# A change to a kernel

A Trainium2 kernel in Tile. Each change is traced through the code before it is run; then its result is given, and at the end why.

## The inputs

From the reference program:

~~~python
kernel_name = 'mk_flamingo_gated_d1_seqx_r8_662c69'
~~~

The reference program's inputs, by name, type and shape:

~~~text
x: float32 [16, 128, 256]
ctx_2048: float32 [16, 128, 256]
g_xattn: float32 [1]
g_ffn: float32 [1]
L0_xattn_Wq: float32 [256, 256]
L0_xattn_bq: float32 [256]
L0_xattn_Wkv: float32 [256, 512]
L0_xattn_bkv: float32 [512]
L0_xattn_Wp: float32 [256, 256]
L0_xattn_bp: float32 [256]
L0_ffn_router_w: float32 [32, 256]
L0_ffn_expert_bias: float32 [32]
L0_ffn_gate_w: float32 [32, 128, 256]
L0_ffn_up_w: float32 [32, 128, 256]
L0_ffn_down_w: float32 [32, 256, 128]
L0_ffn_shared_gate_w: float32 [128, 256]
L0_ffn_shared_up_w: float32 [128, 256]
L0_ffn_shared_down_w: float32 [256, 128]
~~~

## The kernel

This version passes the check below. Parts that the changes do not touch are left out, as marked.

~~~python
import math
from collections import deque
from contextlib import ExitStack
import concourse.bass as bass
import concourse.tile as tile
from concourse import mybir
from concourse.bass import ds, ts
from concourse.masks import make_identity, make_upper_triangular
from concourse._compat import with_exitstack
F32 = mybir.dt.float32
BF16 = mybir.dt.bfloat16
F16 = mybir.dt.float16
U8 = mybir.dt.uint8
I8 = mybir.dt.int8
# ... lines 15 to 18 left out
AX = mybir.AxisListType
PSUM = bass.MemoryType.PSUM
DRAM = bass.MemoryType.DRAM
P = 128
T = 2048
D = 256
H = 16
HD = 16
E = 32
TOPK = 4
NQB = T // P
NKB = T // P
# ... lines 31 to 38 left out
NB = 512
GROUPS = [4, 4]
PER = 2
# ... lines 42 to 51 left out
SIZE_A = 1024
PIECES = (("m1", 0), ("m1", 256), ("m0", 256))
CUTS = ((0, (0, 512, 1024)), (2, (0, 512, 1024)))
EXP_CUTS = ((0, 1024), (0, 512, 1024))
N_CUTS = sum(len(c) - 1 for _, c in CUTS)
N_EXP = sum(len(c) - 1 for c in EXP_CUTS)
LAT = 0.2
# ... lines 59 to 66 left out
class Part:
    def __init__(
        self, pe=0.0, act=0.0, dve=0.0, pool=0.0, dma=0.0, wait=0.0, either=False, res=(), after=None, bank=None, busy=None, flow=False
    ):
        self.pe, self.act, self.dve, self.pool, self.dma = pe, act, dve, pool, dma
        self.wait, self.either, self.res, self.after, self.bank = wait, either, res, after, bank
        self.busy, self.flow = pe if busy is None else busy, flow
def on_pe(t, **kw):
    return Part(pe=t, res=("psum",), **kw)
def on_dve(t, **kw):
    return Part(dve=t, **kw)
def on_act(t, **kw):
    return Part(act=t, **kw)
def on_any(n=256, times=1, **kw):
    return Part(act=times * act_time(n), dve=times * dve_time(n), either=True, **kw)
def other(wait=0.0, **kw):
    return Part(wait=wait, **kw)
class Op:
    def __init__(self, key, engine, time, deps, emit, prev):
        self.key, self.engine, self.time, self.deps = key, engine, time, deps
        self.emit, self.prev = emit, prev
class Work:
    ENGINES = ("pe", "act", "dve")
    def __init__(self):
        self.tasks = []
        self.free = {}
        self.now = {e: 0.0 for e in self.ENGINES + ("pool", "dma")}
        self.queues = {e: deque() for e in self.ENGINES}
        self.pending, self.ends = {}, {}
        self.last = {}
        self.banks = {}
        self.budget = {e: 0.0 for e in self.ENGINES}
        self.pe_busy = 0.0
        self.alone = False
        self.engine = "act"
        self.current = None
# ... lines 103 to 126 left out
        self.now[o.engine] = start + o.time
        self.ends[o.key] = o.engine, start + o.time
# ... lines 129 to 131 left out
    def add(self, gen, rank, at=None):
        t = {"gen": gen, "part": None, "rank": rank, "bank": None, "ready": 0.0, "busy": False}
        if at is None:
            at = self.current["ready"] if self.current else max(self.now[e] for e in self.ENGINES)
        t["ready"] = at
        self.tasks.append(t)
        self.tasks.sort(key=lambda t: t["rank"])
        self.fetch(t)
        return t
# ... lines 141 to 152 left out
        if p.after is not None and p.after not in self.ends:
            return False
        return all(self.free.get(r) for r in p.res)
# ... lines 156 to 158 left out
    def begin(self, t):
        p = t["part"]
        at = t["ready"]
        if p.after is not None and p.after in self.ends:
            at = max(at, self.ends[p.after][1] + LAT)
        bank = p.bank or t["bank"]
        if p.pe:
            if "psum" in p.res:
                at = max(at, min(self.bank_free(b[0], "pe") for b in self.free["psum"]))
            elif bank:
                at = max(at, self.bank_free(bank, "pe"))
# ... lines 170 to 180 left out
    def do_part(self, t, start, e, n):
# ... lines 182 to 188 left out
        if p.pool:
            self.now["pool"] = end = max(self.now["pool"], end + LAT * bool(e)) + p.pool
        ready = end
        if p.dma:
            end = self.transfer(end, p.dma)
        bank = p.bank or t["bank"]
        t["ready"] = ready if p.flow else end + LAT
        self.fetch(t)
        bank = bank if e != "pe" or p.bank else t["bank"]
        if bank and e:
            self.banks[bank] = e, start + n
    def transfer(self, at, n):
        self.now["dma"] = max(self.now["dma"], at + 1.4) + n
        return self.now["dma"] + 1.0
# ... lines 203 to 205 left out
    def run(self):
        while self.tasks or self.pending:
            memo = {}
            best = None
            heads = {}
            for e, q in self.queues.items():
                if q:
                    o = q[0]
                    heads[e] = start = self.op_start(o, memo)
                    if not any(d in self.pending for d in o.deps):
                        if best is None or start - 0.05 < best[0]:
                            best = start - 0.05, o, start, None, 0.0, 0.0
            for t in self.tasks:
                if not self.able(t):
                    continue
                start, e, n = self.begin(t)
                late = max(0.0, start + n - heads[e]) if e in heads else 0.0
                if late > 0.05 and late > self.budget[e]:
                    continue
                key = start - 0.2 + 0.03 * t["rank"]
                if best is None or key < best[0]:
                    best = key, t, start, e, n, late
            _, what, start, e, n, late = best
            if isinstance(what, Op):
                self.do_op(what, start)
            else:
                if late > 0.05:
                    self.budget[e] -= late
                self.do_part(what, start, e, n)
    def step(self, t):
        if not self.able(t):
            t = next(
                o for o in self.tasks
# ... lines 239 to 241 left out
    def finish(self, t):
        while t in self.tasks:
            self.step(t)
@with_exitstack
def flamingo_kernel(
    ctx: ExitStack,
    tc: tile.TileContext,
    x: bass.AP,
    ctx_t: bass.AP,
    g_xattn: bass.AP,
    g_ffn: bass.AP,
    wq: bass.AP,
    bq: bass.AP,
    wkv: bass.AP,
    bk: bass.AP,
    bv: bass.AP,
    wp: bass.AP,
    bp: bass.AP,
    router_t: bass.AP,
    expert_bias: bass.AP,
    experts: bass.AP,
    out: bass.AP,
):
    nc = tc.nc
    def pool(name, bufs, **kw):
        return ctx.enter_context(tc.tile_pool(name=name, bufs=bufs, **kw))
# ... lines 268 to 280 stand in the diff
    wordp = pool("wordp", N_WORDS)
    qk = pool("qk", 1)
    small = pool("small", 3)
    xs = pool("xs", 1)
# ... lines 285 to 299 stand in the diff
            free["psum"].append(self.at)
            if self.task:
                self.task["bank"] = None
    def evac(to, src, scale=None):
        if routed.engine == "act":
            if scale is None:
                nc.scalar.copy(to, src)
            else:
                nc.scalar.activation(to, src, AF.Copy, scale=scale)
        elif scale is None:
# ... lines 310 to 317 stand in the diff
    nc.vector.tensor_copy(identr, ident)
    ones3 = const.tile([3, P], BF16, name="ones3")
    nc.vector.memset(ones3, 1.0)
    bias3 = const.tile([3, 3 * D], BF16, name="bias3")
    neghalf = const.tile([P, 2], F32, name="neghalf")
    nc.vector.memset(neghalf, -0.5)
    ones2 = const.tile([P, 2], F16, name="ones2")
# ... lines 325 to 343 stand in the diff
                nc.vector.scalar_tensor_tensor(
                    bias3[:, ts(i, D)] if k == 2 else acc, src_k, one, acc, ALU.mult, ALU.add
                )
    kTs = [big.tile([P, T], F32R, tag="big", name=f"kT{i}") for i in range(H // 2)]
    qTb = [big.tile([P, H, P], F32R, tag="big", name=f"qT{i}") for i in range(N_QT)]
    for qT in qTb:
        nc.gpsimd.memset(qT.bitcast(F32), 0.0)
    v_sb = const.tile([P, NKB, D], F16, name="v_sb")
    v_off = const.tile([2, 4, D], BF16, name="v_off")
    v_step = const.tile([P, 2], F32, name="v_step")
    words = []
    for i in range(N_WORDS):
        w = wordp.tile([P, T], F16, tag="words", name=f"words{i}")
# ... lines 357 to 366 stand in the diff
        amax = small.tile([P, n, 1], F32, tag="amax", name=f"amax_{name}")
        nc.vector.tensor_reduce(amax, src, AX.X, ALU.max, apply_absolute_value=True)
        yield on_dve(0.08)
        step = small.tile([P, n, 1], F32, tag="step", name=f"step_{name}")
        nc.vector.tensor_scalar(step, amax, 1.0 / 127.0, 1e-8, ALU.mult, ALU.max)
        inv = small.tile([P, n, 1], F32, tag="inv", name=f"inv_{name}")
# ... lines 373 to 394 stand in the diff
    gates = const.tile([P, 2], F32, name="gates")
# ... lines 396 to 438 stand in the diff
            to[:, :, :, 0, :],
            hi.rearrange("p n (o d) -> p n o d", o=1).to_broadcast([P, 32, 2, HD]),
# ... lines 441 to 487 stand in the diff
                    ps[0:2, ts(g, P)], ones2, v_sb[:, 4 * g + i, ts(c2, P)],
# ... lines 489 to 499 stand in the diff
    def layernorm(src, to, nb, name):
        st = small.tile([P, nb, 6], F32, tag=f"st{nb}", name=f"st_{name}")
        mv = small.tile([P, nb, 2], F32, tag=f"mv{nb}", name=f"mv_{name}")
        for b in range(nb):
            yield on_dve(0.34)
            nc.vector.bn_stats(st[:, b, :], src[:, b, :])
        yield on_dve(0.1 * nb + 0.1, pool=0.75 + (not routed.alone) * 1.7 * nb)
        for b in range(nb):
# ... lines 508 to 512 left out
        if routed.alone:
            yield on_dve(0.3 * nb)
        for b in range(nb):
            linear().tensor_scalar(
                to[:, b, :], src[:, b, :], mv[:, b, 0:1], rstd[:, b : b + 1],
# ... lines 518 to 521 left out
    def turned(src, to):
        yield on_pe(0.22)
        ps = Piece()
        for c in range(2):
            nc.tensor.transpose(ps[:, ts(c, P)], src[:, ts(c, P)], ident)
        yield on_any()
        evac(to, ps[:, :].rearrange("p (c t) -> p c t", t=P))
        ps.give()
    qTs, tqs, sums, oraw = {}, {}, {}, {}
    def prepare(qb):
        yield other(dma=0.36)
        n = f"q{qb}"
        xq = xs.tile([P, 1, D], F32, tag="xq", name=f"x{n}")
        nc.sync.dma_start(xq, x_p[:, qb : qb + 1, :])
        xn = qk.tile([P, 1, D], F32, tag="xn", name=f"xn{n}")
# ... lines 537 to 550 stand in the diff
        yield on_dve(0.2, pool=3.4)
        hi = qk.tile([P, H, HD], F32, tag="hi", name=f"hi_{n}")
        nc.vector.tensor_scalar(
            hi.bitcast(I32), tq.bitcast(I32), HIGH12, None, ALU.bitwise_and
        )
        qp = qk.tile([P, H, 4, HD], F32R, tag="qp", name=f"qp{qb}")
        for i in range(2):
            nc.gpsimd.tensor_copy(qp[:, :, i, :], hi)
            nc.gpsimd.tensor_tensor(qp[:, :, 2 + i, :], tq, hi, ALU.subtract)
        tqs[qb] = qp
    def turn_queries(qb):
        qT = qTb[qb % N_QT]
        q2 = tqs[qb].rearrange("p (j e) i d -> p j (e i d)", e=2)
        for g in range(4):
            yield on_pe(0.12)
            ps = Piece()
            pr = ps[:, :].bitcast(F32R)
            for j in range(2):
                nc.tensor.transpose(pr[:, ts(j, P)], q2[:, 2 * g + j, :], identr)
            yield on_any(256, times=2)
            for e in range(2):
                pp = slice(64 * e, 64 * e + 64)
                evac(qT[pp, 4 * g + e : 4 * g + 4 : 2, :], pr[pp].rearrange("p (j q) -> p j q", q=P))
            ps.give()
        free["qp"].append(0)
        qTs[qb] = qT
    mxs, nTs = {}, {}
    def place(u, c):
        a = SIZE_A
        return (f"a{u % 2}" if c == 0 else "x"), (T - a if c else a), (a if c else 0)
    touched = {}
    def touch(key, ins, a, b):
        before = touched.setdefault(key, deque(maxlen=8))
        for other_ins, a2, b2 in before:
            if (b <= a2 or b2 <= a) and ins.ins.engine != other_ins.ins.engine:
                tc.declare_no_dep(ins.ins, other_ins.ins, reason="another bank of PSUM")
        before.append((ins, a, b))
    def minima(u):
        return mxs[u - u % N_MX][:, u % N_MX, :]
    def scores(u, c, i):
        qb, h = divmod(u, H)
        key, n, k0 = place(u, c)
        e = i * NB
        ins = nc.tensor.matmul(
            psum[key][:, ds(e, NB)], qTs[qb][:, h, :], kTs[h // 2][:, ds(k0 + e, NB)],
            start=True, stop=True,
        )
        touch(key, ins, e, e + NB)
    def minimum(u, c, i):
        key, n, k0 = place(u, c)
        if c == 0 and i == 0 and u % N_MX == 0:
            mxs[u] = small.tile([P, N_MX, 5], F32, tag="mx", name=f"mx{u}", bufs=2)
        first, cuts = CUTS[c]
        a, b = cuts[i : i + 2]
        k = first + i
        ins = nc.vector.tensor_scalar(
            unread[k][:, : b - a], psum[key][:, a:b], LOG255, None,
# ... lines 608 to 610 left out
    def bias(u):
        mx = minima(u)
        nc.vector.tensor_reduce(mx[:, 4:5], mx[:, :N_CUTS], AX.X, ALU.min)
    def exponential(u, c, i):
        qb, h = divmod(u, H)
        key, n, k0 = place(u, c)
        if qb % 2 == 0 and h == 0 and c == 1 and i == 0:
            sums[qb // 2] = small.tile([P, 2, H, N_EXP], F32, tag="sums", name=f"sums{qb}")
# ... lines 619 to 622 left out
        ins = nc.scalar.activation(
            o, psum[key][:, a:b], AF.Exp, bias=minima(u)[:, 4:5], scale=-1.0,
            accum_out=sums[qb // 2][:, qb % 2, h, j : j + 1],
        )
        touch(key, ins, a, b)
    def turn_dma(u):
        nT = nts.tile([P, NKB, P], F16, tag="nT", name=f"nT{u}")
        nc.sync.dma_start_transpose(nT, words[u % N_WORDS])
        nTs[u] = [nT[:, kb, :] for kb in range(NKB)]
    def products(u):
        qb, h = divmod(u, H)
        ps = psum["m0"]
        hs = ts(h, HD)
        o = ps[:, ts(u % 4, HD)]
        nT = nTs.pop(u)
        for g in range(4):
            nc.tensor.matmul(o, negk, v_off[:, g, hs], start=(g == 0), stop=False)
            for kb in range(4 * g, 4 * g + 4):
                nc.tensor.matmul(o, nT[kb], v_sb[:, kb, hs], start=False, stop=(kb == NKB - 1))
    def keep_warm(n):
        for i in range(n):
            nc.tensor.matmul(
                psum["m0"][:, 64:PIECE], warm[:, :P], warm[:, 64:], start=True, stop=True
            )
    def keep_products(u):
        qb, h = divmod(u, H)
        if qb % 2 == 0 and h == 1:
            while qb // 2 - 2 in oraw:
                routed.step(finishing[0])
            oraw[qb // 2] = xs.tile([P, 2, D], F32, tag="oraw", name=f"oraw{qb}", bufs=2)
        evac(
            oraw[qb // 2][:, qb % 2, ds((h - 1) * HD, 2 * HD)],
            psum["m0"][:, ds((u - 1) % 4 * HD, 2 * HD)],
        )
    groups = []
    for g, npair in enumerate(GROUPS):
# ... lines 659 to 661 left out
        groups.append(dict(
# ... lines 663 to 665 left out
            h=dram.tile([nt, D], F32, name=f"h{g}"),
            y=dram.tile([(E + nov) * P, D], F32, name=f"y{g}"),
            u=const.tile([P, 2 * npair, E], F32, name=f"u{g}"),
            acc=const.tile([P, E], BF16, name=f"acc{g}"),
            base=dram.tile([npair, P, 2, D], F32, name=f"base{g}"),
        ))
    def group_of(pr):
        return next(g for g in groups if g["p0"] <= pr < g["p0"] + g["np"])
    upper = const.tile([P, P], BF16, name="upper")
    uppere = const.tile([E, E], BF16, name="uppere")
    onesb = const.tile([P, P], BF16, name="onesb")
    onesh = const.tile([E, P], F16, name="onesh")
    e_cap = const.tile([P, E], F32, name="e_cap")
    ecol = const.tile([E, 1], F32, name="ecol")
    pcol = const.tile([P, 1], F32, name="pcol")
# ... lines 681 to 686 stand in the diff
        nc.vector.tensor_tensor(uf, uf, ident, ALU.add)
        nc.vector.tensor_copy(uppere, uf[0:E, 0:E])
        nc.vector.memset(onesb, 1.0)
        nc.vector.memset(onesh, 1.0)
        nc.vector.memset(ones4, 1.0)
        it = tmp.tile([P, P], I32, tag="it", name="it")
        nc.gpsimd.iota(it, [[1, P]], base=0, channel_multiplier=0)
        nc.vector.tensor_copy(jrow, it)
        nc.vector.tensor_scalar(e_cap, jrow[:, :E], float(CAP), None, ALU.mult)
        ip = tmp.tile([P, 1], I32, tag="ip", name="ip")
        nc.gpsimd.iota(ip, [[0, 1]], base=0, channel_multiplier=1)
        nc.vector.tensor_copy(pcol, ip)
        nc.vector.tensor_copy(ecol, pcol[0:E, :])
        zero = tmp.tile([P, E * CAP * 2 // P // 8], F32, tag="zero", name="zero")
        nc.vector.memset(zero, 0.0)
        for g in groups:
            nc.vector.memset(g["acc"], 0.0)
            for i in range(8):
                n = E * CAP // 8
                nc.sync.dma_start(
                    g["slots"][ds(i * n, n), :].rearrange("(p n) d -> p (n d)", p=P), zero
                )
# ... lines 709 to 714 stand in the diff
        for i in range(N_WTS):
            new_weights([moe.tile([P, 3 * D], F32, name=f"w{i}_{c}") for c in range(PER)])
        for i in range(N_QUAD):
            new_quad(moe.tile([P, 2, PER, D], F32, name=f"quad{i}"))
        free["out"].append(moe.tile([P, 2, D], F32, name="out0"))
    def new_weights(ws):
        free["w"].append(ws)
    def new_quad(two):
        n = next(quad_names)
        free["quad"].append((two, const.tile([P, PER, 2], F32, name=f"tb{n}")))
    quad_names = iter(range(100))
    def new_big():
        two = big.tile([P, PER, 3 * D], F32, tag="big", name=f"wb{len(free['w'])}")
        new_weights([two[:, c] for c in range(PER)])
    def after_attention():
        for i in range(N_NT):
            new_quad(nts.tile([P, 2, PER, D], F32, tag="nT", name=f"quadt{i}"))
        for i in range(N_WORDS):
            free["out"].append(wordp.tile([P, 2, D], F32, tag="words", name=f"outw{i}"))
    sel = const.tile([P, 2, E + 8], F32, name="sel")
    nc.gpsimd.memset(sel[:, :, E:], FAR)
    def finish(pr):
        yield on_dve(0.2, dma=0.01)
        fin = late["fin"]
        g = group_of(pr)
        def f(name):
            return fin.tile([P, 2, D], F32, tag="f", name=f"{name}{pr}")
        xf = xs.tile([P, 2, D], F32, tag="xf", name=f"xf{pr}")
        nc.sync.dma_start(xf, x_p[:, ts(pr, 2), :])
        sm = sums.pop(pr)
        r = small.tile([P, 2 * H, 1], F32, tag="r", name=f"r{pr}")
        s2 = sm.rearrange("p b h c -> p (b h) c")
        nc.vector.tensor_reduce(r, s2, AX.X, ALU.add)
        yield on_dve(0.4, pool=1.1)
# ... lines 749 to 751 left out
        nc.gpsimd.tensor_tensor(
            o.rearrange("p b (h d) -> p (b h) d", d=HD),
            oraw.pop(pr).rearrange("p b (h d) -> p (b h) d", d=HD),
            r.to_broadcast([P, 2 * H, HD]),
# ... lines 756 to 758 left out
        for b in range(2):
            yield from turned(o[:, b, :], oT[:, b])
        for b in range(2):
            yield on_pe(1.0)
            ps = Piece()
            nc.tensor.matmul(ps[:, :], ones3, bias3[:, ts(2, D)], start=True, stop=False)
# ... lines 765 to 768 left out
            yield on_dve(0.35)
            nc.vector.tensor_tensor(xf[:, b, :], ps[:, :], xf[:, b, :], ALU.add)
            ps.give()
        hn = f("hn")
        yield from layernorm(xf, hn, 2, f"h{pr}")
        nc.sync.dma_start(
            g["h"][ds((pr - g["p0"]) * 2 * P, 2 * P), :].rearrange("(b p) d -> p b d", p=P), hn
        )
        hT = f("hT").rearrange("p b (c t) -> p b c t", c=2)
        for b in range(2):
            yield from turned(hn[:, b, :], hT[:, b])
        ps = None
        for b in range(2):
            yield on_pe(0.87, busy=0.1) if b == 0 else Part(pe=0.87, busy=0.1)
            ps = ps or Piece()
            for c in range(2):
                nc.tensor.matmul(
                    ps[:, ts(b, E)], hT[:, b, c, :], wr_sb[:, c, :],
                    start=(c == 0), stop=(c == 1),
                )
        yield from route(pr, g, ps)
        yield from expert(
            [hT[:, b] for b in range(2)], [shared_w] * 2, [f("cl"), f("tm")], shared_sum(pr, xf)
        )
        nc.sync.dma_start(g["base"][pr - g["p0"]], xf)
# ... lines 794 to 815 left out
        yield on_act(0.36, pool=0 if routed.alone else 1.9)
# ... lines 817 to 839 left out
    def route(pr, g, ps):
# ... lines 841 to 850 left out
        nc.scalar.activation(ex, ab, AF.Exp, scale=-1.0)
# ... lines 852 to 871 left out
        for _ in range(3):
# ... lines 873 to 892 left out
        yield on_dve(0.2, pool=0.3)
# ... lines 894 to 901 left out
        yield on_dve(0.25, pool=0.3)
# ... lines 903 to 907 left out
        ps = Piece()
        acc = g["acc"]
# ... lines 910 to 915 left out
        yield on_dve(0.2, pool=1.2)
# ... lines 917 to 973 left out
    def plan(g):
# ... lines 975 to 980 left out
        ps = Piece()
        nc.tensor.matmul(ps[0:E, :P], g["acc"], onesb, start=True, stop=True)
# ... lines 983 to 991 left out
        ps = Piece()
# ... lines 993 to 1018 left out
        ps = Piece()
# ... lines 1020 to 1023 left out
        at = const.tile([1, 2, nov], I32, name=f"at{n}")
# ... lines 1025 to 1046 left out
        yield on_dve(0.8, pool=2.0)
# ... lines 1048 to 1068 left out
    def quad(g, q):
        n = f"{g['i']}_{q}"
        yield other(dma=0.12, res=("quad",))
        token = free["quad"].pop(0)
        two, tb = token
# ... lines 1074 to 1077 left out
        yield other(pool=2.2, dma=0.73)
# ... lines 1079 to 1084 left out
        while q not in g["ws"]:
            yield other(wait=0.5)
        routed.current["ready"] = max(routed.current["ready"], g["ws"][q][1])
        ws, _ = g["ws"].pop(q)
# ... lines 1089 to 1100 left out
    def load_weights():
        for g in groups:
            for q in range((E + g["nov"]) // PER):
                while q * PER >= E and "at" not in g:
                    yield other(wait=1.0)
                yield other(dma=2.2, res=("w",))
                ws = free["w"].pop(0)
                for c in range(PER):
                    t0 = q * PER + c
                    row = t0 * P if t0 < E else at_tile(g, 0, t0 - E)
                    nc.sync.dma_start(ws[c], experts[ds(row, P), :])
                g["ws"][q] = ws, routed.current["ready"]
    def experts_of(g):
        while g["open"]:
            yield other(wait=1)
        nq = (E + g["nov"]) // PER
        live = []
        for q in range(nq):
            while sum(t in routed.tasks for t in live) >= MOST:
                yield other(wait=1)
            live.append(routed.add(quad(g, q), 3))
        routed.add(collect(g, live), 5)
    def collect(g, live):
        while any(t in routed.tasks for t in live):
            yield other(wait=1)
        p0 = 0
        while p0 < g["np"]:
            n = max(1, min(len(free["out"]), g["np"] - p0))
            accs = []
            for pi in range(p0, p0 + n):
                yield other(dma=0.73, res=("out",))
                acc = free["out"].pop(0)
                accs.append(acc)
                nc.sync.dma_start(acc, g["base"][pi])
            for k in range(TOPK):
                for pi, acc in enumerate(accs, p0):
                    for b in range(2):
                        yield other(pool=1.1, dma=0.4, flow=len(accs) > 1)
                        nc.gpsimd.indirect_dma_start(
                            out=acc[:, b, :], out_offset=None, in_=g["y"][:, :],
# ... lines 1141 to 1145 left out
            for pi, acc in enumerate(accs, p0):
                yield other(dma=0.73)
                nc.sync.dma_start(out_p[:, ts(g["p0"] + pi, 2), :], acc)
                free["out"].append(acc)
            p0 += n
    ready = deque()
    def expert_work():
        while ready:
            yield from experts_of(ready[0])
# ... lines 1155 to 1157 left out
    def finish_work():
        while done:
            pr = done[0]
            yield from finish(pr)
            g = group_of(pr)
            if pr == g["p0"] + g["np"] - 1:
                yield from plan(g)
                ready.append(g)
# ... lines 1166 to 1168 left out
    def run(gen):
        try:
            while True:
                next(gen)
        except StopIteration as e:
            return e.value
    stack = ctx.enter_context(ExitStack())
    stack.enter_context(
        tc.manual_schedule(
            engines={
                mybir.EngineType.PE, mybir.EngineType.Activation, mybir.EngineType.DVE,
                mybir.EngineType.SP, mybir.EngineType.Pool,
# ... lines 1181 to 1211 stand in the diff
    def exp_time(c, i):
        a, b = EXP_CUTS[c][i : i + 2]
        return (172 + b - a) / 1200 + 0.09
    def max_time(c, i):
        a, b = CUTS[c][1][i : i + 2]
        return dve_time(b - a)
    def first_scores(u):
        if u % H == 0 and u // H in turn_q:
            routed.finish(turn_q.pop(u // H))
        scores(u, 0, 0)
    def last_scores(u):
        scores(u, 1, 1)
        qb, h = divmod(u, H)
        if qb == NQB - 1 and h % 2:
            new_big()
        if h == H - 1 and qb + 2 < NQB:
            routed.finish(preps.pop(qb + 2))
            turn_q[qb + 2] = routed.add(turn_queries(qb + 2), 1)
    def first_exponential(u):
# ... lines 1231 to 1237 stand in the diff
        i = len(EXP_CUTS[0]) - 2
        exponential(u, 0, i)
        while u - produced[0] >= N_NT:
            routed.step(pv_task)
        turn_dma(u)
        routed.ends[("t", u)] = "dma", routed.transfer(routed.now["act"], 1.79) + MARGIN
        if u == units - 1:
            routed.alone = True
            free["psum"] += [(k, at) for k in ("a0", "a1", "x") for at in (0, NB)]
            for i in range(N_QT):
                new_big()
    def warm_scores(u):
        scores(u, 0, 1)
        n = math.ceil((WARM - routed.pe_busy) / 0.08)
        if n > 0:
            keep_warm(n)
            routed.now["pe"] += n * 0.08
        routed.pe_busy = 0.0
    produced = [0]
    def all_products():
        for u in range(units):
            yield Part(pe=0.5, after=("t", u), bank="m0", busy=0.15)
            products(u)
            produced[0] = u + 1
            if u == units - 1:
                after_attention()
            if u % 2 == 1:
                yield Part(act=0.08, dve=0.1, either=True, bank="m0")
                keep_products(u)
                if u % (2 * H) == 2 * H - 1:
                    done.append(u // (2 * H))
                    if len(done) == 1:
# ... lines 1270 to 1276 stand in the diff
        mx, ma = len(CUTS[1][1]) - 1, len(CUTS[0][1]) - 1
        def a_scores(u):
            if u >= units:
                return
            dep = [("ea", u - 2, na - 1)]
            op(("sa", u, 0), "pe", 0.213, dep, partial_op(first_scores, u))
            op(("sa", u, 1), "pe", 0.213, dep, partial_op(warm_scores, u))
            for i in range(ma):
                op(("ma", u, i), "dve", max_time(0, i), [("sa", u, 1 if i or ma == 1 else 0)],
                   partial_op(minimum, u, 0, i))
        def x_scores(u):
# ... lines 1288 to 1295 left out
            op(("bias", u), "dve", 0.2, [], partial_op(bias, u))
# ... lines 1297 to 1299 left out
        for u in range(units):
            for i in range(nx):
                op(("ex", u, i), "act", exp_time(1, i), [("bias", u), ("t", u - N_WORDS)],
                   partial_op(*((exponential, u, 1, i) if i else (first_exponential, u))))
            for i in range(na):
                op(("ea", u, i), "act", exp_time(0, i), [("bias", u)],
# ... lines 1306 to 1310 left out
    routed.run()
    stack.close()
def kernel(**inputs):
    import numpy as np
    import concourse.bacc as bacc
    from concourse.bass_utils import run_bass_kernel_spmd
    a = {k: np.asarray(v) for k, v in inputs.items()}
    B, S, _ = a["x"].shape
# ... lines 1319 to 1325 left out
    gate_up = np.concatenate([gate, up], axis=-1).reshape(E + 1, P, 2 * D)
    down = np.swapaxes(all_experts("down_w", "shared_down_w"), -1, -2)
    bkv = a["L0_xattn_bkv"]
    arrays = {
        "x": a["x"].reshape(T, D),
        "ctx_t": chunks(a["ctx_2048"].reshape(T, D)),
        "g_xattn": a["g_xattn"],
        "g_ffn": a["g_ffn"],
        "wq": a["L0_xattn_Wq"],
        "bq": a["L0_xattn_bq"],
        "wkv": a["L0_xattn_Wkv"],
        "bk": bkv[:D],
        "bv": bkv[D:].reshape(2, P).T,
        "wp": a["L0_xattn_Wp"],
        "bp": a["L0_xattn_bp"],
        "router_t": chunks(a["L0_ffn_router_w"]),
        "expert_bias": a["L0_ffn_expert_bias"],
        "experts": np.concatenate([gate_up, down], axis=-1).reshape((E + 1) * P, 3 * D),
    }
    arrays = {f"in_{k}": np.ascontiguousarray(v) for k, v in arrays.items()}
    nc = bacc.Bacc("TRN2", target_bir_lowering=False, num_devices=1)
    args = [
        nc.dram_tensor(k, v.shape, mybir.dt.from_np(v.dtype), kind="ExternalInput").ap()
        for k, v in arrays.items()
    ]
    args.append(nc.dram_tensor("out_x", (T, D), F32, kind="ExternalOutput").ap())
# ... lines 1352 to 1355 left out
~~~

## The check

Each version is built for the chip and then run in the instruction-level simulator with its race detector on. The run must end, and the outputs must be finite and agree with the reference within bounds. A version can fail by a data race, a semaphore race, a deadlock, NaN or inf, wrong values, a read of memory that it has not written, or a refusal by the build. The simulator fills memory that was never written with NaN and refuses most reads of bytes that still belong to an earlier tile. Tile gives a tile its slot at its first write; tiles of one tag take their slots in the order in which the code first writes them, while other ready work may be reordered; a deadlock over slots is found when the kernel is built. The race detector takes semaphore waits and drains, with what follows from them, as order. Queue order serves between TensorE's matmuls and transposes, except in the row-tile case below; on another engine it does not order a compute instruction's write after an earlier compute instruction's read, whatever the distance. It also counts as data races, when nothing orders them, two engines on one PSUM bank and 32-partition quadrant, reads included; two matmuls from different row tiles of one tiling mode into one bank and quadrant; and two Pool instructions in which different Q7 cores both read or both write the same 16 partitions, the cores being counted from each operand's start partition. A wait on an engine's compute instruction covers its earlier compute instructions. Most reads of SBUF or PSUM bytes last written under another tensor's name are refused, padding included.

## Change 1, to the kernel above

~~~diff
--- before.py
+++ after.py
@@ -268,13 +268,7 @@
     x_p = x.rearrange("(n p) d -> p n d", p=P)
     out_p = out.rearrange("(n p) d -> p n d", p=P)
     const = pool("const", 1)
-    psum_pool = pool("psum", 1, space=PSUM)
-    psum = {
-        k: psum_pool.tile([P, n], F32, name=f"ps_{k}")
-        for k, n in (
-            ("a0", SIZE_A), ("a1", SIZE_A), ("x", T - SIZE_A), ("m0", NB), ("m1", NB),
-        )
-    }
+    psum = {}
     dram = pool("dram", 1, space=DRAM)
     big = pool("big", H // 2 + N_QT)
     nts = pool("nts", N_NT)
@@ -285,15 +279,15 @@
     routed = Work()
     free = routed.free
     PIECE = D
-    free.update(psum=list(PIECES), qp=[0], w=[], quad=[], out=[])
+    free.update(psum=[], qp=[0], w=[], quad=[], out=[])
     class Piece:
-        def __init__(self):
+        def __init__(self, n=PIECE):
             self.at = min(free["psum"], key=lambda p: routed.bank_free(p[0], "pe"))
             free["psum"].remove(self.at)
             self.task = routed.current
             if self.task:
                 self.task["bank"] = self.at[0]
-            self.tile = psum[self.at[0]][:, ds(self.at[1], PIECE)]
+            self.tile = psum[self.at[0]][:, ds(self.at[1], n)]
         def __getitem__(self, key):
             return self.tile[key]
         def give(self):
@@ -310,8 +304,30 @@
             nc.vector.tensor_copy(to, src)
         else:
             nc.vector.tensor_scalar(to, src, scale, None, ALU.mult)
+    kv_stack = ExitStack()
+    kv = kv_stack.enter_context(tc.tile_pool(name="kv", bufs=1))
+    first = kv_stack.enter_context(tc.tile_pool(name="first", bufs=1, space=PSUM))
+    for i in range(8):
+        psum[f"k{i}"] = first.tile([P, NB], F32, name=f"ps_k{i}")
+        free["psum"].append((f"k{i}", 0))
+    warm = const.tile([P, PIECE], BF16, name="warm")
+    nc.vector.memset(warm, 1.0)
     bv_sb = const.tile([P, 2], F32, name="bv_sb")
+    wk_sb = kv.tile([P, 2, D], F32, name="wk_sb")
+    wv_sb = kv.tile([P, 2, D], F32, name="wv_sb")
+    ctx_sb = [kv.tile([P, 2, NB], F32, name=f"ctx{j}") for j in range(4)]
+    b3 = [kv.tile([3, D], F32, name=f"b{i}") for i in range(2)]
+    wq_sb = const.tile([P, 2, D], F32, name="wq_sb")
+    wkv_c = wkv.rearrange("(c p) f -> p c f", p=P)
+    nc.scalar.dma_start(b3[0], bk.partition_broadcast(3))
+    nc.sync.dma_start(wk_sb, wkv_c[:, :, :D])
+    for j in range(4):
+        (nc.sync if j % 2 else nc.scalar).dma_start(ctx_sb[j], ctx_t[:, :, ts(j, NB)])
+        if j == 0:
+            nc.scalar.dma_start(b3[1], bq.partition_broadcast(3))
+            nc.sync.dma_start(wq_sb, wq.rearrange("(c p) f -> p c f", p=P))
     nc.scalar.dma_start(bv_sb, bv)
+    nc.sync.dma_start(wv_sb, wkv_c[:, :, D:])
     ident = const.tile([P, P], F32, name="ident")
     make_identity(nc, ident)
     identr = const.tile([P, P], F32R, name="identr")
@@ -325,19 +341,19 @@
     nc.vector.memset(ones2, 1.0)
     negk = const.tile([2, P], BF16, name="negk")
     nc.vector.memset(negk, -1024.0)
-    def split_bias(i, src, scale, tmp):
-        b = tmp.tile([3, D], F32, tag="b", name=f"b{i}")
-        nc.scalar.dma_start(b, src.partition_broadcast(3))
+    def split_bias(i, b, acc, t, scale):
+        yield on_dve(0.4)
         if scale is not None:
             nc.vector.tensor_scalar(b, b, scale, None, ALU.mult)
-        t = tmp.tile([3, 2, D], BF16, tag="bt", name=f"bt{i}")
-        acc = tmp.tile([3, D], F32, tag="bacc", name=f"bacc{i}")
         for k in range(3):
             one = ident[0:3, k : k + 1]
             if k < 2:
+                yield on_dve(0.35)
                 nc.vector.tensor_copy(t[:, k, :], b)
+                yield on_dve(0.35)
                 nc.vector.tensor_tensor(b, b, t[:, k, :], ALU.subtract)
             src_k = t[:, k, :] if k < 2 else b
+            yield on_dve(0.35)
             if k == 0:
                 nc.vector.tensor_scalar(acc, src_k, one, None, ALU.mult)
             else:
@@ -357,10 +373,8 @@
         nc.gpsimd.memset(w, 1024.0)
         words.append(w)
     between = const.tile([1, 1], F32, name="between")
-    warm = const.tile([P, PIECE], BF16, name="warm")
-    nc.gpsimd.memset(warm, 1.0)
     unread = [const.tile([P, n], U8, name=f"unread{i}") for i, n in enumerate((512, 512, 512, 512))]
-    def quantised(src, at, name):
+    def quantised(src, ti, tq, name):
         n = src.shape[1]
         f = n * HD / 960
         yield on_dve(f + 0.06)
@@ -373,22 +387,9 @@
         yield on_dve(0.17)
         nc.vector.reciprocal(inv, step)
         yield on_dve(f + 0.06)
-        ti = at.tile([P, n, HD], I8, tag="ti", name=f"ti_{name}")
         nc.vector.tensor_tensor(ti, src, inv.to_broadcast([P, n, HD]), ALU.mult)
         yield on_dve(f + 0.06)
-        tq = at.tile([P, n, HD], F32, tag="tq", name=f"tq_{name}")
         nc.vector.tensor_tensor(tq, ti, step.to_broadcast([P, n, HD]), ALU.mult)
-        return tq
-    kv_stack = ExitStack()
-    kv = kv_stack.enter_context(tc.tile_pool(name="kv", bufs=1))
-    wkv_sb = kv.tile([P, 2, 2 * D], F32, name="wkv_sb")
-    nc.sync.dma_start(wkv_sb, wkv.rearrange("(c p) f -> p c f", p=P))
-    ctx_sb = kv.tile([P, 2, T], F32, name="ctx_sb")
-    for j in range(4):
-        (nc.sync if j % 2 else nc.scalar).dma_start(
-            ctx_sb[:, :, ts(j, 512)], ctx_t[:, :, ts(j, 512)]
-        )
-    wq_sb = const.tile([P, 2, D], F32, name="wq_sb")
     wp_sb = const.tile([P, 2, D], F32, name="wp_sb")
     wr_sb = const.tile([P, 2, E], F32, name="wr_sb")
     eb_sb = const.tile([P, E], F32, name="eb_sb")
@@ -396,43 +397,65 @@
     tgate = const.tile([P, 2], F32, name="tgate")
     shared_w = const.tile([P, 3 * D], F32, name="shared_w")
     shared_p = const.tile([P, 1], F32, name="shared_p")
-    def weights():
-        nc.sync.dma_start(wq_sb, wq.rearrange("(c p) f -> p c f", p=P))
+    def first_weights():
+        bacc = kv.tile([3, D], F32, name="bacc")
+        bterm = kv.tile([3, 2, D], BF16, name="bterm")
+        yield from split_bias(0, b3[0], bacc, bterm, None)
+        routed.ends["bk"] = "dve", routed.now["dve"]
+        yield on_dve(0.35)
         nc.vector.tensor_scalar(wq_sb, wq_sb, -0.25, None, ALU.mult)
-        split_bias(1, bq, -0.25, kv)
+        yield from split_bias(1, b3[1], bacc, bterm, -0.25)
+        routed.ends["bq"] = "dve", routed.now["dve"]
     def late_weights():
+        yield other(dma=2.5)
+        two = late["fin"].tile([3, 2, D], F32, tag="f", name="b2")
+        bterm = late["fin"].tile([3, 2, D], BF16, tag="f", name="bterm2")
+        b = two[:, 0, :]
+        nc.sync.dma_start(b, bp.partition_broadcast(3))
         nc.sync.dma_start(wp_sb, wp.rearrange("(c p) f -> p c f", p=P))
         nc.sync.dma_start(wr_sb, router_t)
         nc.sync.dma_start(eb_sb, expert_bias.partition_broadcast(P))
         nc.sync.dma_start(gates[:, 0:1], g_xattn.partition_broadcast(P))
         nc.sync.dma_start(gates[:, 1:2], g_ffn.partition_broadcast(P))
         nc.sync.dma_start(shared_w, experts[ds(E * P, P), :])
+        yield on_act(0.2)
         nc.scalar.activation(tgate, gates, AF.Tanh)
+        yield on_dve(0.07)
         nc.vector.tensor_scalar(shared_p, tgate[:, 1:2], 0.5, None, ALU.mult)
         for c in range(2):
+            yield on_dve(0.35)
             nc.vector.tensor_scalar(
                 wp_sb[:, c, :], wp_sb[:, c, :], v_step[:, c : c + 1], tgate[:, 0:1],
                 ALU.mult, ALU.mult,
             )
-        split_bias(2, bp, tgate[0:3, 0:1], kv)
-    def bank(i):
-        return psum[("a0", "a1", "x")[i // 2]][:, ts(i % 2, NB)]
-    def keys_product(hg, tg, ps):
+        yield from split_bias(2, b, two[:, 1, :], bterm, tgate[0:3, 0:1])
+    free.update(ks=[0] * 3, kp=[0] * 2)
+    def keys(hg, tg):
+        n = f"k{hg}_{tg}"
+        yield on_pe(2.0, after="bk")
+        ps = Piece(NB)
         for t in range(4):
             o = ps[:, ts(t, P)]
             nc.tensor.matmul(o, ones3, bias3[:, ds(hg * P, P)], start=True, stop=False)
             for c in range(2):
                 nc.tensor.matmul(
-                    o, ctx_sb[:, c, ts(4 * tg + t, P)], wkv_sb[:, c, ts(hg, P)],
+                    o, ctx_sb[tg][:, c, ts(t, P)], wk_sb[:, c, ts(hg, P)],
                     start=False, stop=(c == 1),
                 )
-    def keys_split(hg, tg, ps):
-        n = f"k{hg}_{tg}"
-        tq = run(quantised(ps.rearrange("p (r d) -> p r d", d=HD), kv, n))
-        hi = kv.tile([P, 32, HD], F32, tag="hi", name=f"hi_{n}")
+        yield other(res=("ks",))
+        free["ks"].pop()
+        two = nts.tile([P, 2, 32, HD], F32, tag="nT", name=f"two{n}")
+        ti = kv.tile([P, 32, HD], I8, tag="ti", name=f"ti{n}", bufs=3)
+        tq, hi = two[:, 0], two[:, 1]
+        yield from quantised(ps[:, :].rearrange("p (r d) -> p r d", d=HD), ti, tq, n)
+        ps.give()
+        yield on_dve(0.35)
         nc.vector.tensor_scalar(
             hi.bitcast(I32), tq.bitcast(I32), HIGH12, None, ALU.bitwise_and
         )
+        yield other(res=("kp",))
+        free["kp"].pop()
+        yield on_act(0.95, pool=2.6)
         kp = kv.tile([P, 4, 8, 64], F32R, tag="kp", name=f"kp{n}", bufs=2)
         to = kp.rearrange("p t h (r i d) -> p (t h) r i d", i=2, d=HD)
         nc.scalar.copy(
@@ -441,47 +464,69 @@
         )
         nc.gpsimd.tensor_tensor(to[:, :, 0, 1, :], tq, hi, ALU.subtract)
         nc.gpsimd.tensor_copy(to[:, :, 1, 1, :], to[:, :, 0, 1, :])
-        return kp
-    def keys_turn(hg, tg, kp, banks):
+        free["ks"].append(0)
+        left = [4]
         for j in range(4):
-            ps = bank(banks[j]).bitcast(F32R)
-            for t in range(4):
-                nc.tensor.transpose(
-                    ps[:, ts(t, P)], kp[:, t, ts(j, 2), :].rearrange("p h w -> p (h w)"), identr
-                )
-            (nc.vector.tensor_copy if j == 3 else nc.scalar.copy)(
-                kTs[4 * hg + j][:, ts(tg, 512)], ps
+            routed.add(turn_keys(hg, tg, kp, j, left), 0)
+    def turn_keys(hg, tg, kp, j, left):
+        yield on_pe(0.25)
+        ps = Piece(NB)
+        pr = ps[:, :].bitcast(F32R)
+        for t in range(4):
+            nc.tensor.transpose(
+                pr[:, ts(t, P)], kp[:, t, ts(j, 2), :].rearrange("p h w -> p (h w)"), identr
             )
-    def values(c2, banks):
+        left[0] -= 1
+        if not left[0]:
+            free["kp"].append(0)
+        yield on_any(NB)
+        evac(kTs[4 * hg + j][:, ts(tg, NB)], pr)
+        ps.give()
+    def values(c2):
+        yield other(res=("kp",))
+        free["kp"].pop()
         vT = kv.tile([P, T], F32, tag="kp", name=f"vT{c2}", bufs=2)
         amax = small.tile([P, 4], F32, tag="vamax", name=f"vamax{c2}")
         for j in range(4):
-            ps = bank(banks[j])
+            yield on_pe(0.87)
+            ps = Piece(NB)
             for c in range(2):
                 nc.tensor.matmul(
-                    ps, wkv_sb[:, c, ds(D + c2 * P, P)], ctx_sb[:, c, ts(j, 512)],
+                    ps[:, :], wv_sb[:, c, ts(c2, P)], ctx_sb[j][:, c, :],
                     start=(c == 0), stop=(c == 1),
                 )
-            nc.scalar.activation(
-                vT[:, ts(j, 512)], ps, AF.Identity, bias=bv_sb[:, c2 : c2 + 1]
-            )
-        for j in range(4):
+            yield on_any(NB)
+            if routed.engine == "act":
+                nc.scalar.activation(
+                    vT[:, ts(j, NB)], ps[:, :], AF.Identity, bias=bv_sb[:, c2 : c2 + 1]
+                )
+            else:
+                nc.vector.tensor_scalar(
+                    vT[:, ts(j, NB)], ps[:, :], bv_sb[:, c2 : c2 + 1], None, ALU.add
+                )
+            ps.give()
+            yield on_dve(0.6)
             nc.vector.tensor_reduce(
-                amax[:, j : j + 1], vT[:, ts(j, 512)], AX.X, ALU.max,
+                amax[:, j : j + 1], vT[:, ts(j, NB)], AX.X, ALU.max,
                 apply_absolute_value=True,
             )
+        yield on_dve(0.4)
         am = small.tile([P, 1], F32, tag="vam", name=f"vam{c2}")
         nc.vector.tensor_reduce(am, amax, AX.X, ALU.max)
         step = v_step[:, c2 : c2 + 1]
         nc.vector.tensor_scalar(step, am, 1.0 / 127.0, 1e-8, ALU.mult, ALU.max)
         inv = small.tile([P, 1], F32, tag="vinv", name=f"vinv{c2}")
         nc.vector.reciprocal(inv, step)
-        vi = kv.tile([P, T], I8, tag="hi", name=f"vi{c2}")
+        yield on_dve(1.25)
+        vi = nts.tile([P, T], I8, tag="nT", name=f"vi{c2}")
+        nc.vector.tensor_scalar(vi, vT, inv, None, ALU.mult)
+        free["kp"].append(0)
+        yield on_dve(1.15, dma=1.8)
         vb = nts.tile([P, T], F16, tag="nT", name=f"vb{c2}")
-        nc.vector.tensor_scalar(vi, vT, inv, None, ALU.mult)
         nc.vector.tensor_copy(vb, vi)
         nc.sync.dma_start_transpose(v_sb[:, :, ts(c2, P)], vb)
-    def value_sums(c2, ps):
+        yield on_pe(0.9)
+        ps = Piece(NB)
         for g in range(4):
             for i in range(4):
                 nc.tensor.matmul(
@@ -489,11 +534,16 @@
                     start=(i == 0), stop=(i == 3),
                 )
         s4 = ps[0:2, :].rearrange("p (g d) -> p g d", d=P)
+        yield on_dve(0.6)
         hi = kv.tile([2, 4, P], BF16, tag="vhi", name=f"vhi{c2}")
         nc.vector.tensor_copy(hi, s4)
+        yield on_dve(0.6)
         lo = kv.tile([2, 4, P], F32, tag="vlo", name=f"vlo{c2}")
         nc.vector.tensor_tensor(lo, s4, hi, ALU.subtract)
+        ps.give()
+        yield on_dve(0.6)
         nc.vector.tensor_scalar(lo, lo, ident[0:2, 1:2], None, ALU.mult)
+        yield on_dve(0.6)
         nc.vector.scalar_tensor_tensor(
             v_off[:, :, ts(c2, P)], hi, ident[0:2, 0:1], lo, ALU.mult, ALU.add
         )
@@ -537,14 +587,16 @@
         yield from layernorm(xq, xn, 1, n)
         xnT = qk.tile([P, 2, P], F32, tag="xnT", name=f"xnT{n}")
         yield from turned(xn[:, 0, :], xnT)
-        yield on_pe(1.0)
+        yield on_pe(1.0, after="bq")
         ps = Piece()
         nc.tensor.matmul(ps[:, :], ones3, bias3[:, ts(1, D)], start=True, stop=False)
         for c in range(2):
             nc.tensor.matmul(
                 ps[:, :], xnT[:, c, :], wq_sb[:, c, :], start=False, stop=(c == 1)
             )
-        tq = yield from quantised(ps[:, :].rearrange("p (r d) -> p r d", d=HD), qk, n)
+        ti = qk.tile([P, H, HD], I8, tag="ti", name=f"ti_{n}")
+        tq = qk.tile([P, H, HD], F32, tag="tq", name=f"tq_{n}")
+        yield from quantised(ps[:, :].rearrange("p (r d) -> p r d", d=HD), ti, tq, n)
         ps.give()
         yield other(res=("qp",))
         free["qp"].pop()
@@ -681,6 +733,7 @@
     ones4 = const.tile([P, TOPK], F32, name="ones4")
     jrow = const.tile([P, P], F32, name="jrow")
     def moe_constants(tmp):
+        yield on_dve(1.7, pool=1.0, dma=6.0)
         uf = tmp.tile([P, P], F32, tag="uf", name="uf")
         make_upper_triangular(nc, uf, 1.0, diag=False)
         nc.vector.tensor_copy(upper, uf)
@@ -709,6 +762,12 @@
     late = {}
     def open_late():
         kv_stack.close()
+        assert not routed.tasks and len(free["psum"]) == 8
+        main = pool("psum", 1, space=PSUM)
+        psum.clear()
+        for k, n in (("a0", SIZE_A), ("a1", SIZE_A), ("x", T - SIZE_A), ("m0", NB), ("m1", NB)):
+            psum[k] = main.tile([P, n], F32, name=f"ps_{k}")
+        free["psum"][:] = PIECES
         late["fin"] = pool("fin", 2)
         late["rt"] = pool("rt", 1)
         moe = pool("moe", 1)
@@ -1181,31 +1240,27 @@
             }
         )
     )
-    split_bias(0, bk, None, kv)
-    weights()
-    moe_constants(kv)
-    steps = [(hg, tg) for hg in range(2) for tg in range(4)]
-    keys_product(0, 0, bank(0))
-    turn = None
-    first = prepare(0)
-    for i, (hg, tg) in enumerate(steps):
-        if i + 1 < len(steps):
-            keys_product(*steps[i + 1], bank((i + 1) % 2))
-        kp = keys_split(hg, tg, bank(i % 2))
-        if turn:
-            keys_turn(*turn)
-        turn = (hg, tg, kp, (2, 3, 4, 5))
-    run(first)
-    keys_turn(*turn)
-    run(turn_queries(0))
-    run(prepare(1))
-    run(turn_queries(1))
+    def first_queries():
+        yield from prepare(0)
+        yield from turn_queries(0)
+    for i in range(60):
+        nc.tensor.matmul(psum["k7"][:, :PIECE], warm[:, :P], warm, start=True, stop=True)
+    routed.add(first_weights(), -1, 3.0)
+    for hg in range(2):
+        for tg in range(4):
+            routed.add(keys(hg, tg), 1, 4.0 + 1.6 * tg)
+    routed.add(first_queries(), 2, 5.0)
     for c2 in range(2):
-        values(c2, (0, 1, 2, 3))
-    for c2 in range(2):
-        value_sums(c2, bank(4 + c2))
-    late_weights()
+        routed.add(values(c2), 3, 10.0)
+    routed.add(moe_constants(kv), 4, 10.0)
+    routed.run()
     open_late()
+    def second_queries():
+        yield from prepare(1)
+        yield from turn_queries(1)
+    turn_q = {1: routed.add(second_queries(), 1)}
+    preps = {}
+    routed.add(late_weights(), 2)
     routed.add(load_weights(), 3, 0.0)
     units = NQB * H
     alone_from = units - 1
@@ -1231,7 +1286,9 @@
         qb, h = divmod(u, H)
         rate = MOE_RATE if u >= SWITCH else RATE
         routed.tick(rate)
-        if h == 0 and qb + 2 < NQB and qb + 2 not in preps:
+        if u == H // 2 and 1 in turn_q:
+            routed.finish(turn_q.pop(1))
+        if h == (0 if qb else H // 2) and qb + 2 < NQB:
             preps[qb + 2] = routed.add(prepare(qb + 2), 1)
         exponential(u, 1, 0)
     def last_exponential(u):
@@ -1270,7 +1327,6 @@
                         finishing[:] = [routed.add(finish_work(), 2)]
     def partial_op(f, *a):
         return lambda: f(*a)
-    preps, turn_q = {}, {}
     def attention():
         op = routed.op
         nx, na = len(EXP_CUTS[1]) - 1, len(EXP_CUTS[0]) - 1
~~~

### Trace

1. The diff in order.
 - The `psum` dictionary starts empty. `Piece` takes a width `n`.
 - Pool `kv` and PSUM pool `first` (k0 to k7, one bank each) open early. `warm` moves to a DVE memset.
 - The loads are split into `wk_sb`, `wv_sb`, four `ctx_sb` tiles and `b3`.
 - `split_bias` becomes a generator using passed buffers. `quantised` takes `ti` and `tq`.
 - `weights` becomes `first_weights`. `late_weights` uses tag "f" of `fin`.
 - `keys`, `turn_keys` and `values` become tasks with tokens ks=3 and kp=2. Tag "nT" of `nts` now holds `two`, `vi` and `vb`.
 - `value_sums` is merged into `values`, with yields around tags "vhi" and "vlo".
 - `prepare` waits on "bq". `moe_constants` is a task.
 - `open_late` creates the main PSUM tiles.
 - The driver runs tasks, and query block 1 moves into attention.

2. PSUM space. `first` holds 8 × [P, 512] F32 = 8 banks of 2 KiB, which is all of PSUM. The main pool holds 2+2+2+1+1 = 8 banks. `kv_stack.close()` comes before `pool("psum", 1, space=PSUM)`, and the assertion requires all eight pieces back with no tasks left. The two layouts do not coexist, so this closes.

3. First writers. `ctx_sb[j]`, `wk_sb`, `wv_sb`, `b3[0]`, `b3[1]` and `wq_sb` are each written whole by DMA under their own names. `warm` is memset before the 60 matmuls into k7. In `values`, `ps[0:2]` is written for g = 0..3, columns 0 to 511, then read as `s4`. `two` is written as `tq` (half 0) and `hi` (half 1) before both are read. `bias3` slice 0 is traced before `ends["bk"]` is set, slice 1 before "bq". The removed joint tile `wkv_sb` has no printed reader left.

4. Operands. The DVE alternative for vT is `tensor_scalar(... ps, bv_sb, ALU.add)`: one PSUM input, a [P,1] scalar, SBUF output. GpSimd takes `tq` and `hi` from `two`, both SBUF. `pr` is an F32R view of one bank, as large as the four transposes. `kp` is 4·8·64·4 = 8192 bytes and `vT` 2048·4 = 8192. `two` is 2·32·16·4 = 4096, the size of `nT`. All legal.

5. Can the token scheme stall the Python scheduler? `keys` keeps its bank while waiting on "ks". There are eight such tasks and eight banks. Three tasks get ks, quantise and call `ps.give()` before asking for kp, so at most five banks stay held by ks waiters. `turn_keys` and `values` can use the other three. The kp token returns when `left[0]` reaches 0. No token cycle forms.

6. Who gets the two kp tokens first? `first_weights` is ready at 3.0. `split_bias` yields 0.4 once and 0.35 seven times, with `end + LAT` between them, so "bk" is at about 3 + 0.4 + 7·(0.35+0.2) = 7.25. The first `keys` product starts near 7.45 and ends near 9.45. Then f + 0.06 = 0.59 on DVE and further parts follow, so it asks for kp well after 10. `values(0)` and `values(1)` are both added at 10.0, and their first part is `other(res=("kp",))`. The key is `start - 0.2 + 0.03 * rank`, about 9.89 for both. Both tokens are free, so both value tasks take them and advance together.

7. Does anything then serialise the value tasks? Per j each takes PE 0.87, an evacuation and DVE 0.6. Both have rank 3. A task that just ran is ready again only at `end + LAT`, so a ready sibling wins by up to 0.2. They alternate, roughly one PE part apart. `vi` takes 1.25 each and `vb` 1.15 each, so they are about 1.2 apart. Then `dma=1.8`: `transfer` sets `now["dma"] = max(now["dma"], at + 1.4) + n`, so the second ends 1.8 after the first. Each has its own Piece and no token covers what follows.

8. The tail in numbers. Let `values(0)` begin its `hi` at 0. DVE parts: `hi` 0–0.6, `lo` 0.8–1.4, scaling of `lo` 1.6–2.2, final `scalar_tensor_tensor` ready at 2.4. `values(1)` is ready for its `hi` about 1.8 and DVE is free at 2.2. Its key is 2.2 − 0.2 + 0.09, below 2.4 − 0.2 + 0.09, so it is emitted first. Resumed rank-1 `keys` on DVE stretch the first task's four parts and widen the window.

9. Does a second slot cover this? The line is `hi = kv.tile([2, 4, P], BF16, tag="vhi", name=f"vhi{c2}")` in a pool with `bufs=1`, without a `bufs` argument. `vhi1` therefore needs `vhi0` released. The last reader of `vhi0` is the `scalar_tensor_tensor` that step 8 places later on the same DVE queue. The kernel's `tc.manual_schedule` lists DVE, so DVE keeps the order written and the write waits for an instruction behind it. "vlo" has the same shape. The old code ran `value_sums(0)` to its end before `value_sums(1)`, so one slot was enough there.

10. Tag "nT". ks allows three live `two` tiles. With the alternation, `vi0`, `vi1` and `vb0` may join them, six in all. N_NT stands in a left-out line, so this stays open. With fewer slots it would also end in a slot wait.

11. Tags amax, step and inv in `small` have 3 slots against three `keys` and one `prepare`. Four overlapping lifetimes are conceivable, but DVE mostly alternates between two tasks. This is not shown to fail.

12. Late part. `late_weights` holds both "f" slots (2048 and 1024 bytes) long before the first `finish`, which waits for 32 units. `prepare(2)` is added at u = 8 and popped at the last scores of head 15. `turn_q[1]` is popped at u = 8, before u = 16 needs it. These close.

13. Weighing. Reads, banks and operands hold up. The likely fault is two value tasks interleaving over the single "vhi"/"vlo" slots, with "nT" as a second candidate of the same kind. It rests on modelled times, and parts of `begin` and `do_part` are left out, so some doubt remains. The forecast is a slot deadlock found at build.

Verdict before the run: it deadlocks (chance of passing: 32 in 100).

### Result

The version passed the check.

## Why change 1 passed

A near version read memory that it had not written, or went out of bounds:

~~~text
RuntimeError: Attempt to read data for sbuf tensor bias3_123 (id: 20) accessed memory that's uninitialized
~~~

From that version to this one:

~~~diff
--- before.py
+++ after.py
@@ -402,7 +402,9 @@
         bterm = kv.tile([3, 2, D], BF16, name="bterm")
         yield from split_bias(0, b3[0], bacc, bterm, None)
+        routed.ends["bk"] = "dve", routed.now["dve"]
         yield on_dve(0.35)
         nc.vector.tensor_scalar(wq_sb, wq_sb, -0.25, None, ALU.mult)
         yield from split_bias(1, b3[1], bacc, bterm, -0.25)
+        routed.ends["bq"] = "dve", routed.now["dve"]
     def late_weights():
         yield other(dma=2.5)
@@ -431,5 +433,5 @@
     def keys(hg, tg):
         n = f"k{hg}_{tg}"
-        yield on_pe(2.0)
+        yield on_pe(2.0, after="bk")
         ps = Piece(NB)
         for t in range(4):
@@ -586,5 +588,5 @@
         xnT = qk.tile([P, 2, P], F32, tag="xnT", name=f"xnT{n}")
         yield from turned(xn[:, 0, :], xnT)
-        yield on_pe(1.0)
+        yield on_pe(1.0, after="bq")
         ps = Piece()
         nc.tensor.matmul(ps[:, :], ones3, bias3[:, ts(1, D)], start=True, stop=False)
~~~

The riskiest place is the read of `bias3` by tasks that run beside `first_weights`. The rule comes from the code and the message: a read gets its order from a write already issued, so the scheduler must issue the write first.

`keys` is added at 4.0, 5.6, 7.2 or 8.8. The first `split_bias` starts at 3.0 and has parts of 0.4 and seven of 0.35. With seven gaps of 0.2 it ends near 7.25.

Its last instruction, at k = 2, writes `bias3[:, ts(i, D)]`; only then does `routed.ends["bk"]` get a value. `yield on_pe(2.0, after="bk")` is held by `if p.after is not None and p.after not in self.ends: return False`. The same gate on "bq" holds the query product in `prepare`, and also follows the scaling of `wq_sb`.

The near version lacks both entries and both `after` arguments. Its message names `bias3` as uninitialized. It does not name the reader; likely it is the first key product, eligible at 4.0. In the kernel before the change, straight-line calls protected these reads: `split_bias(0, bk, None, kv)` and `weights()` stood before `keys_product(0, 0, bank(0))` and `prepare(0)`.

On a chip. No chip run of this version is shown, and a pass in the simulator leaves that open.

The trace in hindsight. Steps 8 and 9 went wrong. The slot rule in step 9 is sound: with `bufs=1`, issuing `vhi1` before the last reader of `vhi0` would deadlock. The pass shows that this issue order did not arise.

Step 8 took a spacing of 1.8 and an otherwise empty DVE, then claimed that rank-1 `keys` parts "widen the window". The printed `key = start - 0.2 + 0.03 * t["rank"]` with `key < best[0]` does not bear that out in general: such parts delay `values(0)`, but one that fills its 0.2 gap also removes the sibling's earlier start. Once DVE is busy past 2.4, both value tasks have the same start, and the first in the stable sort, `values(0)`, wins. Its margin was only 0.2, less than one 0.35 part. That such a part, or a wider spacing, separated the tasks is likely; not run in isolation.

Step 3 named the `bias3` order in one sentence but never tested it without the gates. The second suspicion, "nT", caused no failure either.

To carry over. When straight-line setup becomes tasks issued by a cost model, check for each shared constant that its last write is issued before its reader, for example by a gate on an entry set after that write or by a `routed.run()` that ends between them. Before forecasting a slot deadlock from modelled times, apply the scheduler's tie rule with the competing tasks present.
